# A change to a kernel

A Trainium2 kernel in raw Bass for eight cores. Each change is traced through the code before it is run; then its result is given, and at the end why.

## The inputs

From the reference program:

~~~python
kernel_name = 'mk_seq_postln_d1_jaxref_1024_ce3937'
def setup_inputs(seed: int = 0):
    np.random.seed(seed)
    _w = jnp.asarray
    def _L0_attn_setup():
        import jax, jax.numpy as jnp
        import numpy as np
        HEADS = 16
        NUM_CHUNKS = 8
        key = jax.random.key(seed)
        ks = jax.random.split(key, 6)
        B, T, C = (4, 4096, 1024)
        s = 1.0 / np.sqrt(C)
        x = jax.random.normal(ks[0], (B, T, C), jnp.float32)
        Wqkv = jax.random.normal(ks[1], (3 * C, C), jnp.float32) * s
        Wout = jax.random.normal(ks[2], (C, C), jnp.float32) * s
        bout = jnp.zeros((C,), jnp.float32)
        Wl1 = jax.random.normal(ks[3], (64, 1), jnp.float32)
        bl1 = jnp.zeros((64,), jnp.float32)
        Wl2 = jax.random.normal(ks[4], (HEADS, 64), jnp.float32) * 0.125
        bl2 = jnp.zeros((HEADS,), jnp.float32)
        return dict(x=x, Wqkv=Wqkv, Wout=Wout, bout=bout, Wl1=Wl1, bl1=bl1, Wl2=Wl2, bl2=bl2)
    _L0_attn_in = _L0_attn_setup()
    def _L0_ffn_setup():
        import jax, jax.numpy as jnp
        import numpy as np
        E = 8
        key = jax.random.key(seed)
        k0, k1, k2, k3 = jax.random.split(key, 4)
        B, S, H, F = (4, 4096, 1024, 4096)
        x = jax.random.normal(k0, (B, S, H), jnp.float32)
        Wr = jax.random.normal(k1, (E, H), jnp.float32) * 0.02
        W1 = jax.random.normal(k2, (E, H, F), jnp.float32) * 0.02
        b1 = jnp.zeros((E, F), jnp.float32)
        W2 = jax.random.normal(k3, (E, F, H), jnp.float32) * 0.02
        b2 = jnp.zeros((E, H), jnp.float32)
        return {'x': x, 'Wr': Wr, 'W1': W1, 'b1': b1, 'W2': W2, 'b2': b2}
    _L0_ffn_in = _L0_ffn_setup()
    _d = {
        "L0_attn_x": _L0_attn_in["x"],
        "L0_attn_Wqkv": _L0_attn_in["Wqkv"],
        "L0_attn_Wout": _L0_attn_in["Wout"],
        "L0_attn_bout": _L0_attn_in["bout"],
        "L0_attn_Wl1": _L0_attn_in["Wl1"],
        "L0_attn_bl1": _L0_attn_in["bl1"],
        "L0_attn_Wl2": _L0_attn_in["Wl2"],
        "L0_attn_bl2": _L0_attn_in["bl2"],
        "L0_ffn_Wr": _L0_ffn_in["Wr"],
        "L0_ffn_W1": _L0_ffn_in["W1"],
        "L0_ffn_b1": _L0_ffn_in["b1"],
        "L0_ffn_W2": _L0_ffn_in["W2"],
        "L0_ffn_b2": _L0_ffn_in["b2"],
    }
    _x0 = _d["L0_attn_x"]
    _d["L0_attn_x"] = jax.random.normal(jax.random.fold_in(jax.random.key(seed), 1), (8, 2048, 1024), dtype=_x0.dtype)
    del _x0
    return _d
~~~

## The kernel

This version passes the check below. Parts that the changes do not touch are left out, as marked.

~~~python
import numpy as np
import ml_dtypes
import concourse.bass as bass
import concourse.mybir as mybir
from concourse.bass_utils import run_bass_kernel_spmd
F32 = mybir.dt.float32
BF16 = mybir.dt.bfloat16
I32 = mybir.dt.int32
AF = mybir.ActivationFunctionType
ALU = mybir.AluOpType
AX = mybir.AxisListType
T = 2048
C = 1024
H = 16
FF = 4096
NE = 8
EPS = 1e-5
MAGIC = 0x5F1FFFF9
K1 = 0.703952253
K2 = 2.38924456
NP = 32
NU = 64
NT = 16
HS = 68
SEM_NAMES = (
    "cst", "lc", "c_id", "bout_in", "b2_in", "pos", "iota", "logpos", "h1", "small",
    "lam_mm", "lam", "lam0", "lsplit", "c_sel", "warm", "x0c", "l0_mm", "l0_out", "v1_mm", "v1_out", "ln_set",
    "tr_mm", "tr_out", "b6_mm", "b6_out", "b7_mm", "b7_out", "sc_mm", "av_mm", "av_out",
    "mx", "ex", "rc", "psc", "xb", "bn", "mv", "lnv", "rs", "nw", "nrm", "nrmb",
    "h_mm", "gelu", "y_mm", "z2", "rt_mm", "rt_sb", "rtt_mm", "rsm", "rex", "p7", "nmr",
    "x1t0", "x1t1", "x1id", "xb2", "bn2", "mv2", "lnv2", "rs2", "nrm2",
) + tuple(f"wq{j}" for j in range(8)) + tuple(f"wk{j}" for j in range(8)) \
  + tuple(f"wv{n}" for n in range(4)) + tuple(f"wo{n}" for n in range(4)) \
  + tuple(f"xt{b}{n}" for b in range(2) for n in range(4)) \
  + tuple(f"xs{n}" for n in range(2)) \
  + tuple(f"xr_in{i}" for i in range(6)) + tuple(f"z_st{i}" for i in range(6)) \
  + tuple(f"w1img{i}" for i in range(4)) + tuple(f"w2img{i}" for i in range(8)) \
  + tuple(f"w1_in{i}" for i in range(4)) + tuple(f"w2_in{i}" for i in range(8)) \
  + tuple(f"x1_in{i}" for i in range(2)) + tuple(f"out{i}" for i in range(4))
WO_HS = [21 + 2 * w for w in range(16)] + [53, 57, 59, 61, 63, 64, 65, 66]
WO_BY_HS = {i: w for w, i in enumerate(WO_HS)}
LN1_HS = [WO_HS[2 * t + 1] + 1 for t in range(12)]
LN1_BY_HS = {i: t for t, i in enumerate(LN1_HS)}
Z1_STEP = {(i + 1) // 2: t for t, i in enumerate(LN1_HS[:11])}
X1_DMA = 9
X1_STEP = {(i + 1) // 2 + 1: t for t, i in enumerate(LN1_HS[:X1_DMA])}
X1_BY_HS = {66: 9, 67: 10}
SLOT = [(t + 2) % 6 for t in range(NT)]
TURN = [SLOT[:t].count(SLOT[t]) for t in range(NT)]
def x_chunk_at(i):
    s, r = divmod(i - 2, 16)
    return (s + 1, r // 2) if 1 <= s <= 2 and r in (0, 2, 4, 6) else None
TR_USERS = []
B6_USERS = []
B7_USERS = []
for i in range(HS):
    g, odd = divmod(i, 2)
    if i >= 4:
        TR_USERS.append(("t", i - 4))
    if not odd:
        if g < NP:
            B6_USERS.append(("q", g))
            B7_USERS += [("l", g), ("k", g)] if g else [("k", g)]
    else:
        if g == 0:
            B6_USERS.append(("v", 0))
        if 0 < g < NP - 1:
            B6_USERS.append(("v", g + 1))
    if i in WO_BY_HS:
        B7_USERS.append(("wo", WO_BY_HS[i]))
    if i in X1_BY_HS:
        TR_USERS.append(("x1", X1_BY_HS[i]))
B7_USERS += [("wo", w) for w in range(24, 32)]
TR_USERS += [("x1", t) for t in range(11, 16)]
TR_AT = {b: n + 1 for n, b in enumerate(TR_USERS)}
B6_AT = {b: n + 1 for n, b in enumerate(B6_USERS)}
B7_AT = {b: n + 1 for n, b in enumerate(B7_USERS)}
def build_nc():
    nc = bass.Bass("TRN2", target_bir_lowering=False, dynamic_dma_scratch_size=16384)
    x_d = nc.dram_tensor("x", [T, C], F32, kind="ExternalInput")
    xt_d = nc.dram_tensor("xt", [4, 128, 4096], F32, kind="ExternalInput")
    wqk_d = nc.dram_tensor("wqk", [16, 128, 1024], F32, kind="ExternalInput")
    wv_d = nc.dram_tensor("wv", [4, 128, 2048], F32, kind="ExternalInput")
    wo_d = nc.dram_tensor("wo", [4, 128, 2048], F32, kind="ExternalInput")
    bout_d = nc.dram_tensor("bout", [C], F32, kind="ExternalInput")
    cst_d = nc.dram_tensor("cst", [128, 160], F32, kind="ExternalInput")
    lc_d = nc.dram_tensor("lc", [128, 88], F32, kind="ExternalInput")
    w1_d = nc.dram_tensor("w1", [C, FF], F32, kind="ExternalInput")
    w2_d = nc.dram_tensor("w2", [FF, C], F32, kind="ExternalInput")
    b2_d = nc.dram_tensor("b2", [C], F32, kind="ExternalInput")
    out_d = nc.dram_tensor("out", [T, C], F32, kind="ExternalOutput")
    w1img_d = nc.dram_tensor("w1img", [128, 32768], BF16, kind="Internal")
    w2img_d = nc.dram_tensor("w2img", [128, 32768], BF16, kind="Internal")
    z1_d = nc.dram_tensor("z1d", [T, C], F32, kind="Internal")
# ... lines 95 to 98 left out
    sel_d = nc.inline_tensor(sel_np.reshape(128, 1024), name="csel")
    ident_bf_d = nc.inline_tensor(np.eye(128, dtype=ml_dtypes.bfloat16), name="cidbf")
    A = nc.alloc_sbuf_tensor
# ... lines 102 to 121 left out
    wqkvT = A("wqkvT", [128, 24576], BF16)
# ... lines 123 to 140 left out
    sel = at("sel", [128, 1024], BF16, offset=a_w2 + 24576)
# ... lines 142 to 144 left out
    xring = at("xring", [128, 4096], F32, offset=a_w1f)
    h1 = at("h1", [64, 2048], F32, offset=a_x1T)
    lamrow = at("lamrow", [16, 2048], F32, offset=a_x1T + 8192)
    iota = at("iota_sb", [64, 512], F32, offset=a_x1T + 16384)
    lc = at("lc_sb", [128, 88], F32, offset=a_x1T + 18432)
    lmid = at("lmid", [16, 2048], BF16, offset=a_x1T + 24576)
    wl1col, bl1col, bl2col = lc[0:64, 16:17], lc[0:64, 17:18], lc[0:16, 18:19]
    identf = cst[:, 32:160]
    sc_ps = nc.alloc_psum_tensor("sc_ps", [128, 2048], F32)
    tr_ps = nc.alloc_psum_tensor("tr_ps", [128, 1024], BF16)
    av_ps = nc.alloc_psum_tensor("av_ps", [128, 512], F32)
    b6_ps = nc.alloc_psum_tensor("b6_ps", [128, 512], F32)
    b7_ps = nc.alloc_psum_tensor("b7_ps", [128, 512], F32)
    y_ps = (tr_ps[:, :].bitcast(F32), av_ps[:, :], b6_ps[:, :], b7_ps[:, :])
    sem = {s: nc.alloc_semaphore(name=s) for s in SEM_NAMES}
    def ap(t, row, np_, p0, c0, *dims):
        return bass.AP(t, p0 * row + c0, [[row, np_], *[list(d) for d in dims]])
    def xa(t, jh=None):
        buf, o = (xring, SLOT[t] * 1024) if SLOT[t] < 4 else (xres, (SLOT[t] - 4) * 1024)
        if jh is None:
            return buf[:, o:o + 1024]
        return buf[:, o + jh * 512:o + jh * 512 + 512]
    def xf(t, jh=None):
        o = (t % 2) * 1024
        if jh is None:
            return xres[:, o:o + 1024]
        return xres[:, o + jh * 512:o + jh * 512 + 512]
    def rows(d, t):
        return bass.AP(d, t * 128 * 1024, [[1024, 128], [1, 1024]])
    W1_PLACE = (2, 0, 1)
    def w1_at(f, cc):
        fb, f8 = divmod(f, 8)
        if fb == 3:
            return w1f[:, cc * 1024 + f8 * 128:cc * 1024 + f8 * 128 + 128]
        o = W1_PLACE[fb] * 8192 + cc * 1024 + f8 * 128
        return w1r[:, o:o + 128]
    W2_PLACE = (0, 1, 2, 4, 5, 6, 7, 3)
    def w2_at(f, jh):
        o = W2_PLACE[f // 4] * 4096 + (f % 4) * 1024 + jh * 512
        return w2sb[:, o:o + 512]
    def sync_program(e):
        e.dma_start(lc[:, :], lc_d.ap()).then_inc(sem["lc"], 16)
        xs_load(e, 0)
        e.dma_start(sel[:, :], sel_d.ap()).then_inc(sem["c_sel"], 16)
        e.dma_start(identbf[:, :], ident_bf_d.ap()).then_inc(sem["c_id"], 16)
        e.dma_start(cst[:, :], cst_d.ap()).then_inc(sem["cst"], 16)
        for step in range(36):
            if step == 31:
                e.wait_ge(sem["b6_mm"], B6_AT[("v", 31)])
                w1_load(e, 0)
            if step == 5:
                e.wait_ge(sem["x0c"], 2)
            if 5 <= step < 11:
                e.wait_ge(sem["b7_out"], B7_AT[("k", step)])
                if step == 7:
                    e.dma_start(bbc[:, :], bass.AP(bout_d, 0, [[0, 128], [1, 1024]])).then_inc(sem["bout_in"], 16)
                xa_load(e, step - 5)
            if step in Z1_STEP:
                z1_store(e, Z1_STEP[step])
            if step in X1_STEP:
                x1_dma(e, X1_STEP[step])
            if step - 3 in Z1_STEP and Z1_STEP[step - 3] + 6 < NT:
                xa_load(e, Z1_STEP[step - 3] + 6)
            if step == 31:
                e.wait_ge(sem["b7_mm"], B7_AT[("k", 31)])
                w1_load(e, 1)
                w1_load(e, 2)
        for t in range(11, 14):
            z1_store(e, t)
        e.wait_ge(sem["nrmb"], 2)
        for t in range(10, 14):
            e.wait_ge(sem[f"z_st{SLOT[t]}"], 16 * (TURN[t] + 1))
        e.wait_ge(sem["w1img3"], 128)
        e.dma_start(w1f[:, :], bass.AP(w1img_d, 3 * 8192, [[32768, 128], [1, 8192]])).then_inc(sem["w1_in3"], 16)
        z1_store(e, 14)
        e.wait_ge(sem["b7_mm"], B7_AT[("wo", 31)])
        for n in range(3, 7):
            w2_load(e, n)
        z1_store(e, 15)
        e.wait_ge(sem["xb"], 16)
        e.dma_start(bbc[:, :], bass.AP(b2_d, 0, [[0, 128], [1, 1024]])).then_inc(sem["b2_in"], 16)
        e.wait_ge(sem["tr_mm"], TR_AT[("x1", 15)])
        w2_load(e, 7)
        for t in range(2):
            e.wait_ge(sem["nrmb"], 3 + t)
            e.wait_ge(sem[f"z_st{SLOT[14 + t]}"], 16 * (TURN[14 + t] + 1))
            e.dma_start(xf(t), rows(z1_d, t)).then_inc(sem[f"x1_in{t}"], 16)
        for t in range(NT):
            for jh in range(2):
                e.wait_ge(sem["nrm2"], 2 * t + jh + 1)
                e.dma_start(bass.AP(out_d, t * 128 * 1024 + jh * 512, [[1024, 128], [1, 512]]),
                            xf(t, jh)).then_inc(sem[f"out{2 * (t % 2) + jh}"], 16)
            if t + 2 < NT:
                e.wait_ge(sem[f"out{2 * (t % 2)}"], 16 * (t // 2 + 1))
                e.wait_ge(sem[f"out{2 * (t % 2) + 1}"], 16 * (t // 2 + 1))
                e.dma_start(xf(t), rows(z1_d, t + 2)).then_inc(sem[f"x1_in{t % 2}"], 16)
        for n in range(4):
            e.wait_ge(sem[f"out{n}"], 128)
        e.nop()
    def xs_load(e, n):
        e.dma_start(xring[:, n * 1024:n * 1024 + 1024],
                    bass.AP(xt_d, n * 1024, [[4096, 128], [1, 1024]])).then_inc(sem[f"xs{n}"], 16)
    def x1_dma(e, t):
        s, tt = divmod(t, 4)
        e.wait_ge(sem["nrm"], t + 1)
        e.dma_start_transpose(ap(x1T, 16384, 128, 0, s * 4096 + tt * 128, (512, 8), (1, 128)),
                              x1bf[:, (t % 2) * 1024:(t % 2) * 1024 + 1024]).then_inc(sem[f"x1t{t % 2}"], 16)
    def w1_load(e, fb):
        e.wait_ge(sem[f"w1img{fb}"], 128)
        e.dma_start(w1r[:, W1_PLACE[fb] * 8192:W1_PLACE[fb] * 8192 + 8192],
                    bass.AP(w1img_d, fb * 8192, [[32768, 128], [1, 8192]])).then_inc(sem[f"w1_in{fb}"], 16)
    def z1_store(e, t):
        e.wait_ge(sem["b7_out"], B7_AT[("wo", 2 * t + 1)])
        e.dma_start(rows(z1_d, t), xa(t)).then_inc(sem[f"z_st{SLOT[t]}"], 16)
    def xa_load(e, t):
        if t >= 6:
            e.wait_ge(sem["nrm"], t - 5)
            e.wait_ge(sem[f"z_st{SLOT[t]}"], 16 * TURN[t])
        e.dma_start(xa(t), rows(x_d, t)).then_inc(sem[f"xr_in{SLOT[t]}"], 16)
    def w2_load(e, n):
        e.wait_ge(sem[f"w2img{n}"], 64)
        e.dma_start(w2sb[:, W2_PLACE[n] * 4096:W2_PLACE[n] * 4096 + 4096],
                    bass.AP(w2img_d, n * 4096, [[32768, 128], [1, 4096]])).then_inc(sem[f"w2_in{n}"], 16)
    def xt_load(e, s, n):
        o = (s % 2) * 4096 + n * 1024
        e.dma_start(xT[:, o:o + 1024], bass.AP(xt_d, s * 128 * 4096 + n * 1024, [[4096, 128], [1, 1024]])).then_inc(
            sem[f"xt{s % 2}{n}"], 16)
    def wq_load(e, j):
        e.dma_start(wqkvT[:, j * 1024:j * 1024 + 1024], bass.AP(wqk_d, j * 128 * 1024, [[1024, 128], [1, 1024]])).then_inc(
            sem[f"wq{j}"], 16)
    def wk_load(e, j):
        e.dma_start(wqkvT[:, (8 + j) * 1024:(8 + j) * 1024 + 1024],
                    bass.AP(wqk_d, (8 + j) * 128 * 1024, [[1024, 128], [1, 1024]])).then_inc(sem[f"wk{j}"], 16)
    def wv_load(e, n):
        e.dma_start(wqkvT[:, 16384 + n * 2048:16384 + n * 2048 + 2048],
                    bass.AP(wv_d, n * 128 * 2048, [[2048, 128], [1, 2048]])).then_inc(sem[f"wv{n}"], 16)
    def wo_load(e, n):
        e.dma_start(woT[:, n * 2048:n * 2048 + 2048],
                    bass.AP(wo_d, n * 128 * 2048, [[2048, 128], [1, 2048]])).then_inc(sem[f"wo{n}"], 16)
    def gpsimd_program(e):
        wq_load(e, 0)
        e.iota(iota[:, :], [[1, 512]], base=0, channel_multiplier=0,
               allow_small_or_imprecise_dtypes=True).then_inc(sem["iota"], 1)
        xt_load(e, 0, 2)
        wk_load(e, 0)
        xt_load(e, 0, 3)
        wv_load(e, 0)
        wq_load(e, 1)
        wk_load(e, 1)
        wv_load(e, 1)
        for j in range(2, 4):
            wq_load(e, j)
            wk_load(e, j)
        wv_load(e, 2)
        wv_load(e, 3)
        for j in range(4, 8):
            wq_load(e, j)
            wk_load(e, j)
        for n in range(4):
            xt_load(e, 1, n)
        for n in range(4):
            wo_load(e, n)
        for i in range(HS):
            g, odd = divmod(i, 2)
            u = i - 2
            if x_chunk_at(i) is not None:
                s, n = x_chunk_at(i)
                if n == 0:
                    e.wait_ge(sem["b6_mm"], B6_AT[("q", 8 * (s - 2) + 7)])
                    e.wait_ge(sem["b7_mm"], B7_AT[("k", 8 * (s - 2) + 7)])
                xt_load(e, s, n)
            if i in LN1_BY_HS:
                nmr_1(e, LN1_BY_HS[i])
            if 14 <= i < 66:
                image_dma(e, i - 14)
            if 0 <= u < NU:
                e.wait_ge(sem["rc"], u + 1)
                for j in range(4):
# ... lines 323 to 332 left out
        for f in range(12):
            e.dma_start(w2sb[:, f * 1024:f * 1024 + 1024],
                        bass.AP(w2_d, f * 128 * C, [[C, 128], [1, 1024]])).then_inc(sem[f"w2_in{f // 4}"], 16)
        for t in range(12, 16):
            nmr_1(e, t)
    def nmr_1(e, t):
        if t < 12:
            e.wait_ge(sem["rs"], t + 1)
        else:
            e.wait_ge(sem["nw"], 9 * (t - 11))
        e.tensor_scalar(nmr[:, t:t + 1], mv[:, 2 * t:2 * t + 1], rstd[:, t:t + 1], -1.0, ALU.mult, ALU.mult).then_inc(sem["nmr"], 1)
    def image_dma(e, n):
        if n < 32:
            fb, cc = divmod(n, 8)
            e.dma_start(bass.AP(w1img_d, fb * 8192 + cc * 1024, [[32768, 128], [1, 1024]]),
                        bass.AP(w1_d, cc * 128 * FF + fb * 1024, [[FF, 128], [1, 1024]])).then_inc(sem[f"w1img{fb}"], 16)
        else:
            f = n - 20
            e.dma_start(bass.AP(w2img_d, f * 1024, [[32768, 128], [1, 1024]]),
                        bass.AP(w2_d, f * 128 * C, [[C, 128], [1, 1024]])).then_inc(sem[f"w2img{f // 4}"], 16)
    def add_bout(e, t):
        if t == 0:
            e.wait_ge(sem["bout_in"], 16)
        e.wait_ge(sem[f"xr_in{SLOT[t]}"], 16 * (TURN[t] + 1))
        e.tensor_tensor(xa(t), xa(t), bbc[:, :], ALU.add).then_inc(sem["xb"], 1)
    def tensor_program(e):
        def mm(out, lhsT, rhs, start, stop):
            return e.matmul(out, lhsT, rhs, start=start, stop=stop, skip_group_check=True)
        def tr_bank(unit):
            if TR_AT[unit] > 1:
                e.wait_ge(sem["tr_out"], TR_AT[unit] - 1)
        def b6_bank(unit):
            if B6_AT[unit] > 1:
                e.wait_ge(sem["b6_out"], B6_AT[unit] - 1)
        def b7_bank(unit):
            if B7_AT[unit] > 1:
                e.wait_ge(sem["b7_out"], B7_AT[unit] - 1)
        def eight(dst, src):
            for cc in range(8):
                i = e.transpose(dst[:, cc * 128:cc * 128 + 128], src(cc), identbf[:, :])
            return i
        def x1_transpose(t):
            tr_bank(("x1", t))
            if t < 12:
                e.wait_ge(sem["nrm"], t + 1)
            else:
                e.wait_ge(sem["nrmb"], t - 11)
            o = (t % 2) * 1024
            eight(tr_ps, lambda cc: x1bf[:, o + cc * 128:o + cc * 128 + 128]).then_inc(sem["tr_mm"], 1)
        def xt_ready(s, n):
            e.wait_ge(sem[f"xt{s % 2}{n}"], 16 * (s // 2 + (1 if s % 2 or n >= 2 else 0)))
        def xT_at(s, cc, c0, n):
            o = (s % 2) * 4096 + cc * 512 + c0
            return xT[:, o:o + n]
        def q_unit(g):
            s, p = divmod(g, 8)
            b6_bank(("q", g))
            if s == 0:
                e.wait_ge(sem[f"wq{p}"], 16)
            for cc in range(8):
                if s and p == 0 and cc % 2 == 0:
                    xt_ready(s, cc // 2)
                i = mm(b6_ps[:, :], wqkvT[:, p * 1024 + cc * 128:p * 1024 + cc * 128 + 128], xT_at(s, cc, 0, 512), cc == 0, cc == 7)
            i.then_inc(sem["b6_mm"], 1)
        def zeros(n):
            for _ in range(n):
                mm(av_ps[:, :], pex[:, 512:640], pex[:, 0:512], True, True)
        def first_qk():
            def q(*ccs):
                for cc in ccs:
                    i = mm(b6_ps[:, :], wqkvT[:, cc * 128:cc * 128 + 128], xT_at(0, cc, 0, 512), cc == 0, cc == 7)
                return i
            def k(*ccs):
                for cc in ccs:
                    i = mm(b7_ps[:, :], wqkvT[:, 8192 + cc * 128:8192 + cc * 128 + 128], xT_at(0, cc, 0, 512), cc == 0, cc == 7)
                return i
            e.wait_ge(sem["warm"], 1)
            zeros(10)
            e.wait_ge(sem["lc"], 16)
            lam_unit(0)
            zeros(14)
            e.wait_ge(sem["wq0"], 16)
            e.wait_ge(sem["x0c"], 1)
            q(0, 1)
            lam_unit(1)
            lam_unit(2)
            e.wait_ge(sem["x0c"], 2)
            q(2, 3)
            xt_ready(0, 2)
            q(4, 5)
            lam_unit(3)
            e.wait_ge(sem["wk0"], 16)
            k(0, 1, 2, 3, 4, 5)
            xt_ready(0, 3)
            q(6, 7).then_inc(sem["b6_mm"], 1)
            k(6, 7).then_inc(sem["b7_mm"], 1)
            e.wait_ge(sem["c_sel"], 16)
            e.wait_ge(sem["lsplit"], 5)
            mm(av_ps[:, :], sel[:, 0:128], lamq[:, 0:512], True, True).then_inc(sem["l0_mm"], 1)
        def k_unit(g):
            s, p = divmod(g, 8)
            b7_bank(("k", g))
            if s == 0:
                e.wait_ge(sem[f"wk{p}"], 16)
            for cc in range(8):
                o = (8 + p) * 1024 + cc * 128
                i = mm(b7_ps[:, :], wqkvT[:, o:o + 128], xT_at(s, cc, 0, 512), cc == 0, cc == 7)
            i.then_inc(sem["b7_mm"], 1)
        def v_unit(m):
            s, r = divmod(m, 8)
            hv, tt = divmod(r, 4)
            if m != 1:
                b6_bank(("v", m))
            if m < 4:
                bank = y_ps[0] if m == 1 else b6_ps
                a, half = divmod(m, 2)
                e.wait_ge(sem[f"wv{a}"], 16)
                for t2 in range(2):
                    for cc in range(8):
                        o = 16384 + a * 2048 + cc * 256
                        i = mm(bank[:, t2 * 256:t2 * 256 + 256], xT_at(0, cc, (2 * half + t2) * 128, 128),
                               wqkvT[:, o:o + 256], cc == 0, cc == 7)
            else:
                for cc in range(8):
                    if s and r == 0 and cc % 2 == 0:
                        xt_ready(s, cc // 2)
                    if m == 4 and cc % 4 == 0:
                        e.wait_ge(sem[f"wv{2 + cc // 4}"], 16)
                    wv = ap(wqkvT, 24576, 128, 0, 16384 + cc * 256, (2048, 2), (1, 256)) if hv == 0 else \
                        wqkvT[:, 20480 + cc * 512:20480 + cc * 512 + 512]
                    i = mm(b6_ps[:, :], xT_at(s, cc, tt * 128, 128), wv, cc == 0, cc == 7)
            i.then_inc(sem["v1_mm" if m == 1 else "b6_mm"], 1)
        def wo_unit(w):
            s, r = divmod(w, 8)
            tt, jh = divmod(r, 2)
            b7_bank(("wo", w))
            if r == 0:
                e.wait_ge(sem["av_out"], 8 * s + 8)
            for cc in range(8):
                if w < 2 and cc % 4 == 0:
                    e.wait_ge(sem[f"wo{2 * jh + cc // 4}"], 16)
                o = (s % 2) * 4096 + cc * 512 + tt * 128
                i = mm(b7_ps[:, :], aoT[:, o:o + 128], woT[:, jh * 4096 + cc * 512:jh * 4096 + cc * 512 + 512], cc == 0, cc == 7)
            i.then_inc(sem["b7_mm"], 1)
        def score_pair(g):
            e.wait_ge(sem["b6_out"], B6_AT[("q", g)])
            e.wait_ge(sem["b7_out"], B7_AT[("k", g)])
            if g:
                e.wait_ge(sem["ex"], 2 * g)
            else:
                e.wait_ge(sem["lam"], 4)
            for c in range(2):
                o = (g % 4) * 512 + c * 256
                for qb in range(2):
                    for hh in range(2):
                        i = mm(sc_ps[:, c * 1024 + hh * 512 + qb * 256:c * 1024 + hh * 512 + qb * 256 + 256],
                               ap(qT, 2048, 64, 64 * hh, o + qb * 128, (1, 128)),
                               ap(kT, 2048, 64, 64 * hh, o, (1, 256)), True, True)
                i.then_inc(sem["sc_mm"], 1)
        def p_transpose(u):
            tr_bank(("t", u))
            e.wait_ge(sem["psc"], u + 1)
            if u == 0:
                e.wait_ge(sem["v1_out"], 1)
                e.wait_ge(sem["c_id"], 16)
            for hh in range(2):
                for kb in range(2):
                    for qb in range(2):
                        o = (u % 4) * 1024 + (hh * 2 + qb) * 256 + kb * 128
                        d = (hh * 2 + kb) * 256 + qb * 128
                        i = e.transpose(tr_ps[:, d:d + 128], pex[:, o:o + 128], identbf[:, :])
            i.then_inc(sem["tr_mm"], 1)
        def av_pair(g):
            n = g // 4
            e.wait_ge(sem["tr_out"], TR_AT[("t", 2 * g + 1)])
            if g:
                e.wait_ge(sem["av_out"], g)
            e.wait_ge(sem["b6_out"], B6_AT[("v", 4 * n + 3 if n else 3 * (g // 2))])
            for c in range(2):
                for kb in range(2):
# ... lines 513 to 518 left out
        def h_unit(gi, f):
# ... lines 520 to 532 left out
            for cc in range(8):
                o = gi * 4096 + cc * 512
                i = mm(sc_ps[:, (n % 4) * 512:(n % 4) * 512 + 512], w1_at(f, cc), x1T[:, o:o + 512], cc == 0, cc == 7)
            i.then_inc(sem["h_mm"], 1)
        def y_unit(gi, tt, jh):
            n = 8 * gi + 2 * tt + jh
            if n >= 4:
                e.wait_ge(sem["z2"], n - 3)
            elif n == 2:
                e.wait_ge(sem["rsm"], 2)
            for f in range(32):
                if n < 2 and f % 4 == 0:
                    e.wait_ge(sem[f"w2_in{f // 4}"], 64 if f < 12 else 16)
                if tt == 0 and jh == 0:
                    e.wait_ge(sem["gelu"], 32 * gi + f + 1)
                i = mm(y_ps[n % 4], hT[:, f * 512 + tt * 128:f * 512 + tt * 128 + 128], w2_at(f, jh), f == 0, f == 31)
                if n == 0 and f == 15:
                    router_back()
            i.then_inc(sem["y_mm"], 1)
        def router_scores():
            e.wait_ge(sem["tr_out"], TR_AT[("x1", 15)])
            e.wait_ge(sem["b7_out"], B7_AT[("wo", 31)])
            e.wait_ge(sem["small"], 1)
            for cc in range(8):
                for s in range(4):
                    i = mm(ap(b7_ps, 512, 8, 32 * s, 0, (1, 512)), wrT[:, cc * 8:cc * 8 + 8],
                           x1T[:, s * 4096 + cc * 512:s * 4096 + cc * 512 + 512], cc == 0, cc == 7)
            i.then_inc(sem["rt_mm"], 1)
        def router_back():
            e.wait_ge(sem["rt_sb"], 1)
            e.wait_ge(sem["cst"], 16)
            for tt in range(4):
                i = e.transpose(b6_ps[:, tt * 128:tt * 128 + 128], lsc[:, tt * 128:tt * 128 + 128], identf)
            i.then_inc(sem["rtt_mm"], 1)
        def lam_unit(s):
            e.wait_ge(sem["h1"], s + 1)
            i = mm(ap(sc_ps, 2048, 16, 0, s * 512, (1, 512)), lc[0:64, 0:16], h1[:, s * 512:s * 512 + 512], True, True)
            i.then_inc(sem["lam_mm"], 1)
        def lam_rows(g):
            s, p = divmod(g, 8)
            b7_bank(("l", g))
            if p == 0:
                e.wait_ge(sem["lsplit"], 5 * s + 5)
            mm(b7_ps[:, :], sel[:, p * 128:p * 128 + 128], lamq[:, s * 512:s * 512 + 512], True, True).then_inc(sem["b7_mm"], 1)
        first_qk()
        for i in range(HS):
            g, odd = divmod(i, 2)
            u = i - 2
            if i == 64:
                p_transpose(u - 2)
            if 0 <= u < NU and not odd:
                score_pair(u // 2)
            first = odd and i not in WO_BY_HS and i - 1 not in X1_BY_HS
            if first and 0 <= u - 2 < NU:
                p_transpose(u - 2)
            if not odd and 0 < g < NP:
                lam_rows(g)
            if not odd and 0 < g < NP:
                q_unit(g)
            if odd:
                if g == 0:
                    v_unit(0)
                if g + 1 < NP:
                    v_unit(g + 1)
            if i == 66:
                wo_unit(WO_BY_HS[i])
            if not first and 0 <= u - 2 < NU and i != 64:
                p_transpose(u - 2)
            if not odd and 0 < g < NP:
                k_unit(g)
            if i in WO_BY_HS and i != 66:
                wo_unit(WO_BY_HS[i])
            if i == 67:
                h_unit(0, 1)
            if 0 <= u - 2 < NU and (u - 2) % 2:
                av_pair((u - 2) // 2)
            if i in X1_BY_HS:
                x1_transpose(X1_BY_HS[i])
# ... lines 611 to 622 left out
                router_scores()
        for gi in range(4):
            if gi:
                for f in range(32):
                    h_unit(gi, f)
            for tt in range(4):
                for jh in range(2):
                    y_unit(gi, tt, jh)
    def scalar_program(e):
        xs_load(e, 1)
        e.wait_ge(sem["pos"], 1)
        e.activation(lnt[:, 2:3], posb[:, 4:5], AF.Ln).then_inc(sem["ln_set"], 1)
        e.wait_ge(sem["ln_set"], 1)
        e.wait_ge(sem["iota"], 1)
        e.activation(h1[:, 0:512], iota[:, :], AF.Ln, bias=posb[0:64, 0:1], scale=1.0).then_inc(sem["logpos"], 1)
        e.wait_ge(sem["lc"], 16)
        e.wait_ge(sem["logpos"], 1)
        e.activation(h1[:, 0:512], h1[:, 0:512], AF.Relu, bias=bl1col, scale=wl1col).then_inc(sem["h1"], 1)
        for s in range(1, 4):
            e.activation(h1[:, s * 512:s * 512 + 512], iota[:, :], AF.Ln, bias=posb[0:64, s:s + 1], scale=1.0).then_inc(sem["logpos"], 1)
        e.wait_ge(sem["logpos"], 4)
        for s in range(1, 4):
            e.activation(h1[:, s * 512:s * 512 + 512], h1[:, s * 512:s * 512 + 512], AF.Relu,
                         bias=bl1col, scale=wl1col).then_inc(sem["h1"], 1)
        for s in range(4):
            e.wait_ge(sem["lam_mm"], s + 1)
            e.activation(lamrow[:, s * 512:s * 512 + 512], ap(sc_ps, 2048, 16, 0, s * 512, (1, 512)), AF.Sigmoid,
                         bias=bl2col, scale=1.0).then_inc(sem["lam"], 1)
        q_out(e, 0)
        e.wait_ge(sem["l0_mm"], 1)
        e.copy(lams[:, 0:512], av_ps[:, :]).then_inc(sem["l0_out"], 1)
        e.activation(lnt[:, 2:3], posb[:, 4:5], AF.Exp).then_inc(sem["ln_set"], 1)
        e.wait_ge(sem["ln_set"], 2)
        for i in range(HS):
            g, odd = divmod(i, 2)
            u = i - 2
            if i in LN1_BY_HS and i != 65:
                rstd_rows(e, LN1_BY_HS[i])
            if not odd and 0 < g < NP:
                lam_out(e, g)
            if 0 <= u < NU:
                e.wait_ge(sem["mx"], u + 1)
                if u >= 4:
# ... lines 666 to 669 left out
                exp_part(e, u, 1)
            if odd and 0 <= u < NU:
                exp_part(e, u, 2)
                exp_part(e, u, 3).then_inc(sem["ex"], 1)
            if not odd and 0 < g < NP:
                q_out(e, g)
            if odd:
                if g == 0:
                    v_out(e, 0)
                if g + 1 < NP:
                    v_out(e, g + 1)
            if not odd and 0 <= u < NU:
                exp_part(e, u, 2)
                exp_part(e, u, 3).then_inc(sem["ex"], 1)
            if 0 <= u - 2 < NU and (u - 2) % 2:
                av_out(e, (u - 2) // 2)
            if i == 65:
# ... lines 687 to 706 left out
    def rstd_rows(e, t):
        e.wait_ge(sem["mv"], t + 1)
        e.activation(lnt[:, 2:3], mv[:, 2 * t + 1:2 * t + 2], AF.Ln, bias=posb[:, 4:5], scale=1.0).then_inc(sem["lnv"], 1)
        e.wait_ge(sem["lnv"], t + 1)
        e.activation(rstd[:, t:t + 1], lnt[:, 2:3], AF.Exp, scale=-0.5).then_inc(sem["rs"], 1)
    def ln1_act(e, t):
        e.wait_ge(sem["nmr"], t + 1)
        if 2 <= t < X1_DMA + 2:
            e.wait_ge(sem[f"x1t{t % 2}"], 16 * (t // 2))
        elif t >= 2:
            e.wait_ge(sem["tr_mm"], TR_AT[("x1", t - 2)])
        e.activation(x1bf[:, (t % 2) * 1024:(t % 2) * 1024 + 1024], xa(t), AF.Identity, bias=nmr[:, t:t + 1],
                     scale=rstd[:, t:t + 1]).then_inc(sem["nrm"], 1)
    def rstd_out(e, t):
        e.wait_ge(sem["mv2"], t + 1)
        e.activation(lnt[:, 2:3], mv2[:, (t % 2) * 2 + 1:(t % 2) * 2 + 2], AF.Ln, bias=posb[:, 4:5], scale=1.0).then_inc(sem["lnv2"], 1)
        e.wait_ge(sem["lnv2"], t - 11)
        e.activation(rs2[:, t % 2:t % 2 + 1], lnt[:, 2:3], AF.Exp, scale=-0.5).then_inc(sem["rs2"], 1)
    def gelu(e, n):
        gi, f = divmod(n, 32)
        e.wait_ge(sem["h_mm"], n + 1)
        if gi and f == 0:
            e.wait_ge(sem["y_mm"], 8 * gi)
        if n == 0:
            e.wait_ge(sem["sc_mm"], 64)
            e.wait_ge(sem["cst"], 16)
        if n == 24:
            e.wait_ge(sem["av_mm"], 32)
        e.activation(hT[:, f * 512:f * 512 + 512], sc_ps[:, (n % 4) * 512:(n % 4) * 512 + 512], AF.Gelu,
                     bias=cst[:, f:f + 1], scale=1.0).then_inc(sem["gelu"], 1)
    def exp_part(e, u, j):
        b = (u % 2) * 4 + j
        return e.activation(pex[:, (u % 4) * 1024 + j * 256:(u % 4) * 1024 + j * 256 + 256],
                            sc_ps[:, (u % 2) * 1024 + j * 256:(u % 2) * 1024 + j * 256 + 256], AF.Exp,
                            bias=nm[:, b:b + 1], scale=1.0, accum_out=sm[:, b:b + 1])
    def lam_out(e, g):
        e.wait_ge(sem["b7_mm"], B7_AT[("l", g)])
        if g >= 2:
            e.wait_ge(sem["b7_out"], B7_AT[("k", g - 2)])
        e.copy(lams[:, (g % 2) * 512:(g % 2) * 512 + 512], b7_ps[:, :]).then_inc(sem["b7_out"], 1)
    def q_out(e, g):
        e.wait_ge(sem["b6_mm"], B6_AT[("q", g)])
        if g >= 4:
            e.wait_ge(sem["sc_mm"], 2 * (g - 4) + 2)
        e.mul(qT[:, (g % 4) * 512:(g % 4) * 512 + 512], b6_ps[:, :], 0.125).then_inc(sem["b6_out"], 1)
    def v_out(e, m):
        n, tt = divmod(m, 4)
        if m == 1:
            e.wait_ge(sem["v1_mm"], 1)
        else:
            e.wait_ge(sem["b6_mm"], B6_AT[("v", m)])
        if n >= 2 and tt == 0:
            e.wait_ge(sem["av_mm"], 4 * (n - 2) + 4)
        if m < 4:
            a, half = divmod(m, 2)
            e.copy(ap(vtok, 4096, 128, 0, half * 1024 + a * 256, (512, 2), (1, 256)),
                   (y_ps[0] if m == 1 else b6_ps[:, :]).rearrange("p (a b) -> p a b", a=2)).then_inc(
                sem["v1_out" if m == 1 else "b6_out"], 1)
        else:
            o = (n % 2) * 2048 + tt * 512
            e.copy(vtok[:, o:o + 512], b6_ps[:, :]).then_inc(sem["b6_out"], 1)
    def av_out(e, g):
        s, p = divmod(g, 8)
        e.wait_ge(sem["av_mm"], g + 1)
        if s >= 2 and p == 0:
            e.wait_ge(sem["b7_mm"], B7_AT[("wo", 8 * (s - 2) + 7)])
        o = (s % 2) * 4096 + p * 512
        e.copy(aoT[:, o:o + 512], av_ps[:, :]).then_inc(sem["av_out"], 1)
    def x1_rows(e, t):
        e.wait_ge(sem[f"x1_in{t % 2}"], 16 * (t // 2 + 1))
        e.activation(xf(t), xf(t), AF.Identity, bias=nmr[:, t:t + 1], scale=rstd[:, t:t + 1]).then_inc(sem["x1id"], 1)
    def vector_program(e):
        e.memset(pex[:, 0:640], 0.0).then_inc(sem["warm"], 1)
# ... lines 780 to 787 left out
        lam_split(e, 0)
        e.wait_ge(sem["lc"], 16)
        e.tensor_copy(wrT[:, :], lc[:, 24:88]).then_inc(sem["small"], 1)
        e.memset(lsc[:, :], 0.0).then_inc(sem["lam0"], 1)
        for i in range(HS):
# ... lines 793 to 830 left out
    def pt_out(e, v):
        e.wait_ge(sem["tr_mm"], TR_AT[("t", v)])
        if v >= 2:
            e.wait_ge(sem["av_mm"], v // 2)
        e.tensor_copy(pts[:, (v % 2) * 1024:(v % 2) * 1024 + 1024], tr_ps[:, :]).then_inc(sem["tr_out"], 1)
    def row_max(e, u):
        e.wait_ge(sem["sc_mm"], u + 1)
        e.tensor_reduce(nm[:, (u % 2) * 4:(u % 2) * 4 + 4],
                        ap(sc_ps, 2048, 128, 0, (u % 2) * 1024, (256, 4), (1, 256)),
                        AX.X, ALU.max, negate=True).then_inc(sem["mx"], 1)
    def eight_of(t):
        return t[:, :].rearrange("p (a b) -> p a b", a=8)
# ... lines 843 to 855 left out
    def k_out(e, g):
        e.wait_ge(sem["b7_mm"], B7_AT[("k", g)])
        if g:
            e.wait_ge(sem["b7_out"], B7_AT[("l", g)])
        else:
            e.wait_ge(sem["l0_out"], 1)
        if g >= 4:
            e.wait_ge(sem["sc_mm"], 2 * (g - 4) + 2)
        e.tensor_tensor(kT[:, (g % 4) * 512:(g % 4) * 512 + 512], b7_ps[:, :], lams[:, (g % 2) * 512:(g % 2) * 512 + 512],
                        ALU.mult).then_inc(sem["b7_out"], 1)
    def z1_half(e, w):
        t, jh = divmod(w, 2)
        e.wait_ge(sem["b7_mm"], B7_AT[("wo", w)])
        e.wait_ge(sem["xb"], t + 1)
        e.tensor_tensor(xa(t, jh), b7_ps[:, :], xa(t, jh), ALU.add).then_inc(sem["b7_out"], 1)
    def z1_stats(e, w):
        t, jh = divmod(w, 2)
        e.wait_ge(sem["b7_out"], B7_AT[("wo", w)])
        if t:
            e.wait_ge(sem["mv"], t)
        e.bn_stats(bns[:, jh * 6:jh * 6 + 6], xa(t, jh)).then_inc(sem["bn"], 1)
        if jh:
            e.wait_ge(sem["bn"], w + 1)
            e.bn_aggr(mv[:, 2 * t:2 * t + 2], bns[:, 0:12]).then_inc(sem["mv"], 1)
# ... lines 880 to 893 left out
    def ln1_rows(e, t):
        e.wait_ge(sem["mv"], t + 1)
        rsqrt(e, 9 * (t - 12), mv[:, 2 * t + 1:2 * t + 2], rstd[:, t:t + 1])
        e.wait_ge(sem["nw"], 9 * (t - 12) + 9)
        e.wait_ge(sem["tr_mm"], TR_AT[("x1", t - 2)])
        e.tensor_scalar(x1bf[:, (t % 2) * 1024:(t % 2) * 1024 + 1024], xa(t), mv[:, 2 * t:2 * t + 1], rstd[:, t:t + 1],
                        ALU.subtract, ALU.mult).then_inc(sem["nrmb"], 1)
    def x1_out(e, t):
        s, tt = divmod(t, 4)
        e.wait_ge(sem["tr_mm"], TR_AT[("x1", t)])
        e.tensor_copy(ap(x1T, 16384, 128, 0, s * 4096 + tt * 128, (512, 8), (1, 128)), eight_of(tr_ps)).then_inc(sem["tr_out"], 1)
    def router_out(e):
        e.wait_ge(sem["rt_mm"], 1)
# ... lines 907 to 912 left out
        e.wait_ge(sem["rsm"], 1)
        e.tensor_tensor(ex, logits, ap(rst, 48, 128, 0, 0, (4, 4), (1, 4), (0, 8)), ALU.subtract).then_inc(sem["rsm"], 1)
        e.wait_ge(sem["rex"], 1)
        e.tensor_reduce(s, ex, AX.X, ALU.add).then_inc(sem["rsm"], 1)
        e.wait_ge(sem["rsm"], 3)
        e.reciprocal(r, s).then_inc(sem["rsm"], 1)
        e.wait_ge(sem["rsm"], 4)
        e.tensor_tensor(p7[:, :], r, ap(lsc, 512, 128, 0, 7, (8, 16)), ALU.mult).then_inc(sem["p7"], 1)
    def ln2_tile(e, t):
        gi, tt = divmod(t, 4)
# ... lines 923 to 929 left out
        for jh in range(2):
            e.wait_ge(sem["y_mm"], 2 * t + jh + 1)
            e.scalar_tensor_tensor(xf(t, jh), y_ps[(2 * t + jh) % 4], p, xf(t, jh), ALU.mult, ALU.add).then_inc(sem["z2"], 1)
            e.wait_ge(sem["z2"], 2 * t + jh + 1)
            if t:
# ... lines 935 to 941 left out
        if t < 12:
            rsqrt(e, 36 + 9 * t, m[:, 1:2], r)
            e.wait_ge(sem["nw"], 36 + 9 * t + 9)
        else:
            e.wait_ge(sem["rs2"], t - 11)
        for jh in range(2):
# ... lines 948 to 951 left out
        def _(eng):
            tensor_program(eng)
        @block.vector
        def _(eng):
            vector_program(eng)
        @block.scalar
        def _(eng):
            scalar_program(eng)
        @block.gpsimd
        def _(eng):
            gpsimd_program(eng)
        @block.sync
        def _(eng):
            sync_program(eng)
    return nc
_NC_CACHE = None
def kernel(L0_attn_x, L0_attn_Wqkv, L0_attn_Wout, L0_attn_bout, L0_attn_Wl1,
# ... lines 969 to 971 left out
    x = np.ascontiguousarray(np.asarray(L0_attn_x, dtype=np.float32))
    wqkv = np.asarray(L0_attn_Wqkv, np.float32)
    wout = np.asarray(L0_attn_Wout, np.float32)
    wr = np.asarray(L0_ffn_Wr, np.float32)
    bl2 = np.asarray(L0_attn_bl2, np.float32)
    wl2 = np.asarray(L0_attn_Wl2, np.float32)
    cst = np.concatenate([np.asarray(L0_ffn_b1, np.float32)[NE - 1].reshape(32, 128).T,
                          np.eye(128, dtype=np.float32)], axis=1)
    lc = np.zeros((128, 88), np.float32)
    lc[0:64, 0:16] = wl2.T
    lc[0:64, 16] = np.asarray(L0_attn_Wl1, np.float32)[:, 0]
    lc[0:64, 17] = np.asarray(L0_attn_bl1, np.float32)
    lc[0:16, 18] = bl2
    lc[:, 24:88] = wr.reshape(NE, 8, 128).transpose(2, 1, 0).reshape(128, 64)
    common = {
        "wqk": np.ascontiguousarray(wqkv[:2 * C].reshape(16, 128, 8, 128).transpose(0, 3, 2, 1).reshape(16, 128, 1024)),
        "wv": np.ascontiguousarray(np.concatenate([
            wqkv[2 * C:2 * C + 512].reshape(2, 256, 8, 128).transpose(0, 3, 2, 1).reshape(2, 128, 2048),
            wqkv[2 * C + 512:].reshape(512, 2, 4, 128).transpose(1, 3, 2, 0).reshape(2, 128, 2048)], axis=0)),
        "wo": np.ascontiguousarray(wout.reshape(2, 512, 2, 4, 128).transpose(0, 2, 4, 3, 1).reshape(4, 128, 2048)),
        "bout": np.ascontiguousarray(np.asarray(L0_attn_bout, np.float32)),
        "cst": np.ascontiguousarray(cst),
        "lc": lc,
        "w1": np.ascontiguousarray(np.asarray(L0_ffn_W1, np.float32)[NE - 1]),
        "w2": np.ascontiguousarray(np.asarray(L0_ffn_W2, np.float32)[NE - 1]),
        "b2": np.ascontiguousarray(np.asarray(L0_ffn_b2, np.float32)[NE - 1]),
    }
    in_maps = [dict(common, x=np.ascontiguousarray(x[b]),
                    xt=np.ascontiguousarray(x[b].reshape(4, 512, 8, 128).transpose(0, 3, 2, 1).reshape(4, 128, 4096)))
               for b in range(8)]
    res = run_bass_kernel_spmd(nc, in_maps, core_ids=list(range(8)))
    out = np.stack([np.asarray(res.results[b]["out"], dtype=np.float32)
                    for b in range(8)], axis=0)
    return out
~~~

## The check

Each version is built for the chip and then run in the instruction-level simulator with its race detector on. The run must end, and the outputs must be finite and agree with the reference within bounds. A version can fail by a data race, a semaphore race, a deadlock, NaN or inf, wrong values, a read of memory that it has not written, or a refusal by the build. The simulator fills memory that was never written with NaN and refuses most reads of bytes that still belong to an earlier tile. The race detector takes semaphore waits and drains, with what follows from them, as order. Queue order serves between TensorE's matmuls and transposes, except in the row-tile case below; on another engine it does not order a compute instruction's write after an earlier compute instruction's read, whatever the distance. It also counts as data races, when nothing orders them, two engines on one PSUM bank and 32-partition quadrant, reads included; two matmuls from different row tiles of one tiling mode into one bank and quadrant; and two Pool instructions in which different Q7 cores both read or both write the same 16 partitions, the cores being counted from each operand's start partition. A wait on an engine's compute instruction covers its earlier compute instructions. Most reads of SBUF or PSUM bytes last written under another tensor's name are refused, padding included.

## Change 1, to the kernel above

~~~diff
--- before.py
+++ after.py
@@ -30,7 +30,7 @@
     "h_mm", "gelu", "y_mm", "z2", "rt_mm", "rt_sb", "rtt_mm", "rsm", "rex", "p7", "nmr",
     "x1t0", "x1t1", "x1id", "xb2", "bn2", "mv2", "lnv2", "rs2", "nrm2",
 ) + tuple(f"wq{j}" for j in range(8)) + tuple(f"wk{j}" for j in range(8)) \
-  + tuple(f"wv{n}" for n in range(4)) + tuple(f"wo{n}" for n in range(4)) \
+  + ("wv0b",) + tuple(f"wv{n}" for n in range(4)) + tuple(f"wo{n}" for n in range(4)) \
   + tuple(f"xt{b}{n}" for b in range(2) for n in range(4)) \
   + tuple(f"xs{n}" for n in range(2)) \
   + tuple(f"xr_in{i}" for i in range(6)) + tuple(f"z_st{i}" for i in range(6)) \
@@ -185,7 +185,9 @@
     def sync_program(e):
         e.dma_start(lc[:, :], lc_d.ap()).then_inc(sem["lc"], 16)
         xs_load(e, 0)
-        e.dma_start(sel[:, :], sel_d.ap()).then_inc(sem["c_sel"], 16)
+        e.dma_start(sel[:, 0:128], bass.AP(sel_d, 0, [[1024, 128], [1, 128]])).then_inc(sem["c_sel"], 16)
+        e.wait_ge(sem["wv0"], 16)
+        e.dma_start(sel[:, 128:1024], bass.AP(sel_d, 128, [[1024, 128], [1, 896]])).then_inc(sem["c_sel"], 16)
         e.dma_start(identbf[:, :], ident_bf_d.ap()).then_inc(sem["c_id"], 16)
         e.dma_start(cst[:, :], cst_d.ap()).then_inc(sem["cst"], 16)
         for step in range(36):
@@ -278,6 +280,9 @@
     def wv_load(e, n):
         e.dma_start(wqkvT[:, 16384 + n * 2048:16384 + n * 2048 + 2048],
                     bass.AP(wv_d, n * 128 * 2048, [[2048, 128], [1, 2048]])).then_inc(sem[f"wv{n}"], 16)
+    def wv0_load(e, wh):
+        e.dma_start(wqkvT[:, 16384 + wh * 1024:16384 + wh * 1024 + 1024],
+                    bass.AP(wv_d, wh * 1024, [[2048, 128], [1, 1024]])).then_inc(sem["wv0b" if wh else "wv0"], 16)
     def wo_load(e, n):
         e.dma_start(woT[:, n * 2048:n * 2048 + 2048],
                     bass.AP(wo_d, n * 128 * 2048, [[2048, 128], [1, 2048]])).then_inc(sem[f"wo{n}"], 16)
@@ -288,7 +293,8 @@
         xt_load(e, 0, 2)
         wk_load(e, 0)
         xt_load(e, 0, 3)
-        wv_load(e, 0)
+        wv0_load(e, 0)
+        wv0_load(e, 1)
         wq_load(e, 1)
         wk_load(e, 1)
         wv_load(e, 1)
@@ -407,17 +413,17 @@
                     i = mm(b7_ps[:, :], wqkvT[:, 8192 + cc * 128:8192 + cc * 128 + 128], xT_at(0, cc, 0, 512), cc == 0, cc == 7)
                 return i
             e.wait_ge(sem["warm"], 1)
-            zeros(10)
+            zeros(26)
             e.wait_ge(sem["lc"], 16)
             lam_unit(0)
-            zeros(14)
+            zeros(5)
             e.wait_ge(sem["wq0"], 16)
             e.wait_ge(sem["x0c"], 1)
             q(0, 1)
             lam_unit(1)
-            lam_unit(2)
             e.wait_ge(sem["x0c"], 2)
             q(2, 3)
+            lam_unit(2)
             xt_ready(0, 2)
             q(4, 5)
             lam_unit(3)
@@ -441,27 +447,37 @@
         def v_unit(m):
             s, r = divmod(m, 8)
             hv, tt = divmod(r, 4)
-            if m != 1:
-                b6_bank(("v", m))
+            b6_bank(("v", m))
             if m < 4:
-                bank = y_ps[0] if m == 1 else b6_ps
-                a, half = divmod(m, 2)
-                e.wait_ge(sem[f"wv{a}"], 16)
+                half = m % 2
+                e.wait_ge(sem["wv1"], 16)
                 for t2 in range(2):
                     for cc in range(8):
-                        o = 16384 + a * 2048 + cc * 256
-                        i = mm(bank[:, t2 * 256:t2 * 256 + 256], xT_at(0, cc, (2 * half + t2) * 128, 128),
-                               wqkvT[:, o:o + 256], cc == 0, cc == 7)
+                        i = mm(b6_ps[:, t2 * 256:t2 * 256 + 256], xT_at(0, cc, (2 * half + t2) * 128, 128),
+                               ap(wqkvT, 24576, 128, 0, 18432 + cc * 128, (1024, 2), (1, 128)), cc == 0, cc == 7)
             else:
                 for cc in range(8):
                     if s and r == 0 and cc % 2 == 0:
                         xt_ready(s, cc // 2)
                     if m == 4 and cc % 4 == 0:
                         e.wait_ge(sem[f"wv{2 + cc // 4}"], 16)
-                    wv = ap(wqkvT, 24576, 128, 0, 16384 + cc * 256, (2048, 2), (1, 256)) if hv == 0 else \
+                    wv = ap(wqkvT, 24576, 128, 0, 16384 + cc * 128, (1024, 4), (1, 128)) if hv == 0 else \
                         wqkvT[:, 20480 + cc * 512:20480 + cc * 512 + 512]
                     i = mm(b6_ps[:, :], xT_at(s, cc, tt * 128, 128), wv, cc == 0, cc == 7)
-            i.then_inc(sem["v1_mm" if m == 1 else "b6_mm"], 1)
+            i.then_inc(sem["b6_mm"], 1)
+        def first_v(wh):
+            e.wait_ge(sem["wv0b" if wh else "wv0"], 16)
+            if wh == 0:
+                b6_bank(("v", 0))
+            for half in range(2):
+                bank = y_ps[0] if half else b6_ps
+                for t2 in range(2):
+                    for cc in range(8):
+                        o = 16384 + wh * 1024 + cc * 128
+                        i = mm(bank[:, t2 * 256 + wh * 128:t2 * 256 + wh * 128 + 128], xT_at(0, cc, (2 * half + t2) * 128, 128),
+                               wqkvT[:, o:o + 128], cc == 0, cc == 7)
+                if wh:
+                    i.then_inc(sem["v1_mm" if half else "b6_mm"], 1)
         def wo_unit(w):
             s, r = divmod(w, 8)
             tt, jh = divmod(r, 2)
@@ -573,6 +589,8 @@
             b7_bank(("l", g))
             if p == 0:
                 e.wait_ge(sem["lsplit"], 5 * s + 5)
+            if g == 1:
+                e.wait_ge(sem["c_sel"], 32)
             mm(b7_ps[:, :], sel[:, p * 128:p * 128 + 128], lamq[:, s * 512:s * 512 + 512], True, True).then_inc(sem["b7_mm"], 1)
         first_qk()
         for i in range(HS):
@@ -580,7 +598,7 @@
             u = i - 2
             if i == 64:
                 p_transpose(u - 2)
-            if 0 <= u < NU and not odd:
+            if 2 <= u < NU and not odd:
                 score_pair(u // 2)
             first = odd and i not in WO_BY_HS and i - 1 not in X1_BY_HS
             if first and 0 <= u - 2 < NU:
@@ -591,8 +609,10 @@
                 q_unit(g)
             if odd:
                 if g == 0:
-                    v_unit(0)
-                if g + 1 < NP:
+                    first_v(0)
+                    score_pair(0)
+                    first_v(1)
+                elif g + 1 < NP:
                     v_unit(g + 1)
             if i == 66:
                 wo_unit(WO_BY_HS[i])
@@ -635,13 +655,11 @@
         e.wait_ge(sem["ln_set"], 1)
         e.wait_ge(sem["iota"], 1)
         e.activation(h1[:, 0:512], iota[:, :], AF.Ln, bias=posb[0:64, 0:1], scale=1.0).then_inc(sem["logpos"], 1)
-        e.wait_ge(sem["lc"], 16)
-        e.wait_ge(sem["logpos"], 1)
-        e.activation(h1[:, 0:512], h1[:, 0:512], AF.Relu, bias=bl1col, scale=wl1col).then_inc(sem["h1"], 1)
         for s in range(1, 4):
             e.activation(h1[:, s * 512:s * 512 + 512], iota[:, :], AF.Ln, bias=posb[0:64, s:s + 1], scale=1.0).then_inc(sem["logpos"], 1)
+        e.wait_ge(sem["lc"], 16)
         e.wait_ge(sem["logpos"], 4)
-        for s in range(1, 4):
+        for s in range(4):
             e.activation(h1[:, s * 512:s * 512 + 512], h1[:, s * 512:s * 512 + 512], AF.Relu,
                          bias=bl1col, scale=wl1col).then_inc(sem["h1"], 1)
         for s in range(4):
@@ -986,7 +1004,7 @@
     common = {
         "wqk": np.ascontiguousarray(wqkv[:2 * C].reshape(16, 128, 8, 128).transpose(0, 3, 2, 1).reshape(16, 128, 1024)),
         "wv": np.ascontiguousarray(np.concatenate([
-            wqkv[2 * C:2 * C + 512].reshape(2, 256, 8, 128).transpose(0, 3, 2, 1).reshape(2, 128, 2048),
+            wqkv[2 * C:2 * C + 512].reshape(2, 2, 128, 8, 128).transpose(0, 4, 1, 3, 2).reshape(2, 128, 2048),
             wqkv[2 * C + 512:].reshape(512, 2, 4, 128).transpose(1, 3, 2, 0).reshape(2, 128, 2048)], axis=0)),
         "wo": np.ascontiguousarray(wout.reshape(2, 512, 2, 4, 128).transpose(0, 2, 4, 3, 1).reshape(4, 128, 2048)),
         "bout": np.ascontiguousarray(np.asarray(L0_attn_bout, np.float32)),
~~~

### Trace

1. The diff, hunk by hunk.
   - `SEM_NAMES` gains `wv0b`.
   - `sync_program`: the one `sel` load becomes columns 0:128, a wait on `wv0`, then columns 128:1024. Both pieces increment `c_sel` by 16.
   - `wv0_load` replaces `wv_load(e, 0)` with two 1024-column halves on `wv0` and `wv0b`.
   - `first_qk`: the zero-matmul counts become 26 and 5, and `lam_unit(2)` moves after `q(2, 3)`.
   - `v_unit`: units 0 and 1 leave for the new `first_v`; the `wqkvT` patterns change to 128-column pieces.
   - `lam_rows` waits for `c_sel` 32 at g = 1.
   - `score_pair(0)` moves from i = 2 to i = 1, between `first_v(0)` and `first_v(1)`.
   - `scalar_program` does four Ln, then four Relu.
   - `kernel` repacks the first two `wv` blocks.

2. Semaphore count. The literal list has 63 names. The families add 24, 8, 2, 12, 12, 12 and 6, so 139, and `wv0b` makes 140. The Trainium skill gives 256 semaphores per core, of which some are reserved; there should be room.

3. Do packing and reads of `wv` agree? The host reshapes 512 rows to (a, wh, 128 j, cc, p) and transposes to (a, p, wh, cc, j), so a column is wh·1024 + cc·128 + j. `wv0_load(e, 1)` fills 17408:18432 from DRAM offset 1024. `first_v` reads `16384 + wh * 1024 + cc * 128`. Units 2 and 3 read `18432 + cc * 128` with (1024,2),(1,128): 256 columns. Units from 4 read (1024,4): starts 16384, 17408, 18432, 19456 for cc = 0, in feature order. The values agree.

4. Are the loads covered? `first_v(0)` waits for `wv0` 16 and `first_v(1)` for `wv0b` 16, both on the tensor queue ahead of units 2 and 4. Units 2 and 3 wait for `wv1`; unit 4 also waits for `wv2` and `wv3`. Every half has a wait before its first read.

5. Does `first_v` destroy partial sums? In `b6_ps` the (t2, wh) group at columns t2·256 + wh·128 runs its eight matmuls before another group starts. A later `cc == 0` clears only written-bits, not data, by the Trainium skill's PSUM page. Completed groups therefore survive; each bank ends with 512 columns holding t2·256 + wh·128 + j, the layout `v_out` unpacks. Increments come only with wh = 1: half 0 on `b6_mm`, half 1 on `v1_mm`, one each as before. `B6_USERS` still counts v0 and leaves out v1. `v_out(e, 0)` reads `b6_ps` while the half-1 matmuls write the bank of `tr_ps`; the banks differ.

6. Does moving `score_pair(0)` make a cycle? It waits for q0 in `b6_out`, k0 in `b7_out`, and `lam` 4. `q_out(e, 0)` follows the four sigmoids, which need `lam_mm` 4, issued in `first_qk`. `k_out` for g = 0 needs `l0_out`, fed by the `l0_mm` matmul at the end of `first_qk`. The vector loop that calls it is left out. None of these printed waits need `first_v(1)`. The bank `sc_ps` was last read by the sigmoids, covered by `lam` 4. At i = 2 the guard `2 <= u` skips pair 0, so `sc_mm` still counts two per pair.

7. Scalar reorder. `logpos` reaches 4 after the four Ln; the wait for 4 covers all reads by the Relus. `lam_unit(s)` waits for `h1` s + 1, and `h1` increments in order of s. The moved `lam_unit(2)` waits on a count that does not depend on it. `lc` is still awaited before `bl1col` is read.

8. Sync queue. `e.wait_ge(sem["wv0"], 16)` holds `identbf` and `cst` back until a Pool-issued load lands. That load waits on nothing, so no cycle arises. `p_transpose(0)` waits for `c_id`; `router_back` and `gelu` wait for `cst`.

9. Operands of the split. `sel` is [128, 1024]; the two patterns have row step 1024 with counts 128 and 896 and offsets 0 and 128, inside the tensor and disjoint. `l0_mm` reads `sel[:, 0:128]`, only the first piece. `lam_rows` at g = 1 reads `sel[:, 128:256]` behind `c_sel` 32, which asks for both full counts. The data of the later read is covered.

10. Is the earlier wait sound? `first_qk` still has `e.wait_ge(sem["c_sel"], 16)`, and `c_sel` now takes 16 from each of two DMAs. Sync issues the first piece, waits for `wv0`, then issues the second. Does `wv0` 16 imply that the first piece landed? `wv0` is raised only by `wv0_load(e, 0)`, issued from Pool after `wq_load(e, 0)`, iota, two `xt` loads and `wk_load`; no line there waits for `c_sel`. Sync itself does not wait for `c_sel` before the second piece. So both DMAs may be in flight together.

11. What follows. The Trainium skill's DMA page says each engine posts its own +1, that completion is not FIFO per issuing engine, and that with two DMAs in flight on one semaphore a wait can pass on the later one's early increments. Sixteen can then be reached by, for example, 15 increments of the first piece and one of the second. The wait for 16 can be met by different increments, and `sel[:, 0:128]` can then be read by the matmul while part of it is not there. Could the tensor queue gate the second issue? Nothing between the two sync DMAs waits for a tensor or vector semaphore. The suspicion stands.

12. Is this shape used elsewhere with partial counts? `w1img` is awaited only at 128, its total; `w2_in0` to `w2_in2` only at 64, their total. `out` and `z_st` reuse is behind waits for the previous count. `x1t0` and `x1t1` reuse is behind `nrm`, whose activation waits for the earlier transpose. `c_sel` at 16 of 32 is the one partial wait with no order behind it.

13. Weighing. Layout, banks, groups and queue dependences hold in the printed lines. The fault is the `c_sel` wait for 16 with two unordered DMAs on that semaphore. It lies in the order the code gives, whatever timing the run has, so the race detector should report a semaphore race. A data race on `sel[:, 0:128]` is the same fault seen from its bytes and ranks second. The forecast is a semaphore race on `c_sel`.

Verdict before the run: it fails with a semaphore race (chance of passing: 8 in 100).

### Result

The version failed with a semaphore race.

~~~text
SemaphoreRace: PE (I-128) waits for semaphore $114 c_sel >= 16, which can be met by SP (I-8471) (incremented it to 16) and also by SP (I-8473) (incremented it to 32): on hardware the wait may pass after either.
~~~

## Trying a fix

Steps 10 and 11 found this fault: PE (I-128) is the `c_sel` wait for 16 in `first_qk`, SP (I-8471) the load of `sel` columns 0:128, SP (I-8473) the load of columns 128:1024. While both loads raise `c_sel` and the tensor queue waits for 16, the second load must be issued only after the first one's sixteen increments.

~~~diff
--- before.py
+++ after.py
@@ -188,4 +188,5 @@
         e.dma_start(sel[:, 0:128], bass.AP(sel_d, 0, [[1024, 128], [1, 128]])).then_inc(sem["c_sel"], 16)
         e.wait_ge(sem["wv0"], 16)
+        e.wait_ge(sem["c_sel"], 16)
         e.dma_start(sel[:, 128:1024], bass.AP(sel_d, 128, [[1024, 128], [1, 896]])).then_inc(sem["c_sel"], 16)
         e.dma_start(identbf[:, :], ident_bf_d.ap()).then_inc(sem["c_id"], 16)
~~~

When Sync passes the new wait, only the first piece can have raised `c_sel`, so the second piece's increments follow all those that the tensor wait counts. The total stays 32, with no new semaphore or space. The wait needs only a load already issued on Sync, so no cycle arises. What remains is a fault the first one hid, perhaps through left-out vector lines and the moved `score_pair(0)`; the printed waits around it hold. Chance of passing: 89 in 100.

The patched version passed the check.

The run confirms that ordering the second `sel` load behind the first closes the race; it was not run on a chip. The patch cures the fault and keeps every part of the change. It gives up overlap of the two `sel` loads and also holds the issue of `identbf` and `cst` until the first piece lands. A Sync wait on `l0_mm` 1 in that place could also order the increments, after the tensor wait instead; it was not run, and whether it is free of a cycle rests on left-out vector lines, which raise `lsplit` and `x0c`.

## Why change 1 failed

The deciding rule comes from the Trainium skill's DMA page: a DMA's engines post their own increments and finish independently, so with two DMAs in flight on one semaphore a wait for one DMA's count proves neither complete. The wait for 32 was sound because it needs all of both. Before the change one DMA loaded all of `sel`, so the count had one source.

A chip could be harmed too: by that page, the matmul could read part of `sel[:, 0:128]` before it landed. Not run on a chip.

The trace in hindsight. The forecast of a semaphore race on `c_sel` was right. Steps 10 and 11 decided it.

Step 6 says "The bank `sc_ps`"; it is 2048 fp32 per partition, 8192 bytes, so four 2 KiB banks. Its order through `lam` 4 holds all the same. Step 3 says "Units from 4 read (1024,4)", which is too wide: units 4 to 7 have `hv` 1 and read from `20480 + cc * 512`, so that pattern is first read by unit 8, and only by units with `hv` 0. The starts it lists are right for those units, so the layout still agrees.

Step 2 recounts to 63 + 76 + 1 = 140, as stated. Step 6 named the left-out vector loop as unseen. The patched version settles the doubts on the `first_v` layout, the score move and the wait on `wv0` as far as the simulator goes. The data race ranked second in step 13 was not reported for it.

To carry over. When one load is split into two DMAs that keep the same semaphore, check any wait for less than the sum: a wait for the first DMA's full count is sound if the second DMA's increments are ordered after that wait, or after the first DMA's full count.
